# A change to a kernel

A Trainium2 kernel in Tile for eight cores. Each change is traced through the code before it is run; then its result is given, and at the end why.

## The inputs

From the reference program:

~~~python
kernel_name = 'mk_seq_preln_d1_jaxref_r8_150055'
~~~

The reference program's inputs, by name, type and shape, before any split over the cores:

~~~text
L0_attn_x: bfloat16 [16, 256, 128]
L0_attn_w_q: bfloat16 [128, 1024]
L0_attn_w_k: bfloat16 [128, 1024]
L0_attn_w_v: bfloat16 [128, 2048]
L0_attn_w_a: bfloat16 [128, 16]
L0_attn_w_b: bfloat16 [128, 16]
L0_attn_w_g: bfloat16 [128, 2048]
L0_attn_w_out: bfloat16 [2048, 128]
L0_attn_A_log: bfloat16 [16]
L0_attn_dt_bias: bfloat16 [16]
L0_attn_conv_q: bfloat16 [1024, 4]
L0_attn_conv_k: bfloat16 [1024, 4]
L0_attn_conv_v: bfloat16 [2048, 4]
L0_attn_norm_w: bfloat16 [128]
L0_ffn_gate_w: bfloat16 [8, 128]
L0_ffn_wg: bfloat16 [8, 128, 176]
L0_ffn_wu: bfloat16 [8, 128, 176]
L0_ffn_wd: bfloat16 [8, 176, 128]
L0_ffn_swg: bfloat16 [128, 352]
L0_ffn_swu: bfloat16 [128, 352]
L0_ffn_swd: bfloat16 [352, 128]
~~~

## The kernel

This version passes the check below. Parts that the changes do not touch are left out, as marked.

~~~python
import numpy as np
import ml_dtypes
import concourse.bass as bass
import concourse.tile as tile
from concourse import mybir
BF = mybir.dt.bfloat16
F32 = mybir.dt.float32
AF = mybir.ActivationFunctionType
OP = mybir.AluOpType
AX = mybir.AxisListType
DUMP = None
def input_shard_spec():
    return {"L0_attn_x": (("core_a", "core_b", "hbm"), None, None)}
def _consts():
    t = np.arange(128)
    same = (t[:, None] // 64) == (t[None, :] // 64)
    lo = t % 64
    i64 = np.arange(64)
    i32 = np.arange(32)
    q = t // 32
    parts = {}
    parts["ident"] = np.eye(128)
# ... lines 23 to 35 left out
    def lvl(b):
        rr, cc = r[:, None], i32[None, :]
        return (rr // (2 * b) == cc // (2 * b)) & ((rr // b) % 2 == 0) & ((cc // b) % 2 == 1)
# ... lines 39 to 47 left out
    return np.concatenate(cols, 1).astype(ml_dtypes.bfloat16), offs
def bc(ap, axis, n):
    a = ap.unsqueeze(axis)
    s = list(a.shape)
    s[axis] = n
    return a.broadcast_to(s)
def kernel(tc, ins, outs):
    body(tc, ins, outs)
def body(tc, ins, outs, single=False):
    nc = tc.nc
    V, S, P, T = nc.vector, nc.scalar, nc.gpsimd, nc.tensor
    x = ins["L0_attn_x"]
    out = outs[0]
    def dump(name, ap, shape, dt=F32):
        if single and DUMP is not None:
            DUMP(name, ap, shape, dt)
    nosync = mybir.DependencyInfo(mybir.DependencyClass.NoSync, mybir.DependencyReason.DATA)
    ph = {"load": None, "insts": []}
    def act_phase(name):
        ld = S.preload_act_table_set(name)
        for i in ph["insts"]:
            tc.add_manual_dep(ld.ins, i.ins.name, nosync, reason="act table phase")
        ph["load"], ph["insts"] = ld, [ld]
    def act(**kw):
        i = S.activation(**kw)
        tc.add_manual_dep(i.ins, ph["load"].ins.name, nosync, reason="act table phase")
        ph["insts"].append(i)
        return i
    from contextlib import ExitStack
    with ExitStack() as es:
        cp = es.enter_context(tc.tile_pool(name="const", bufs=1))
# ... lines 79 to 81 left out
        zp = esw.enter_context(tc.tile_pool(name="zero", bufs=1))
        wp2 = esw.enter_context(tc.tile_pool(name="work2", bufs=2))
        wp1 = esw.enter_context(tc.tile_pool(name="work1", bufs=1))
        _ctr = [0]
        def nm(pfx):
            _ctr[0] += 1
            return "%s_%d" % (pfx, _ctr[0])
        def ps2(shape, dt=F32):
            return pp2.tile(shape, dt, name=nm("p2"), tag="p2")
        def ps1(shape, dt=F32):
            return pp1.tile(shape, dt, name=nm("p1"), tag="p1")
        def w2(shape, dt, tag):
            return wp2.tile(shape, dt, name=nm(tag), tag=tag)
        def w1(shape, dt, tag):
            return wp1.tile(shape, dt, name=nm(tag), tag=tag)
        cur = [cp]
        def ct(shape, dt=BF, name=None):
            name = name or nm("c")
            return cur[0].tile(shape, dt, name=name, tag=name)
        es2 = ExitStack()
        ep = es2.enter_context(tc.tile_pool(name="early", bufs=1))
        ep2 = es2.enter_context(tc.tile_pool(name="early2", bufs=2))
        ep3 = es2.enter_context(tc.tile_pool(name="early3", bufs=3))
        def et(shape, dt, name):
            return ep.tile(shape, dt, name=name, tag=name)
        def e2(shape, dt, tag):
            return ep2.tile(shape, dt, name=nm(tag), tag=tag)
# ... lines 109 to 118 left out
        def C(k):
            o, n = offs[k]
            return cst[:, o:o + n]
# ... lines 122 to 133 left out
        for m2 in range(4):
            cq = ep3.tile([128, 2, 256, 4], BF, name=nm("cq"), tag="cq")
            for kq, k_ in enumerate("kq"):
                nc.sync.dma_start(out=cq[:, kq].rearrange("p c j -> p (c j)"), in_=convf[k_][m2 * 1024:(m2 + 1) * 1024].partition_broadcast(128))
            cqs.append(cq)
# ... lines 139 to 142 left out
        cvs = []
        for nb in range(4):
            cv = ep3.tile([128, 512, 4], BF, name=nm("cq"), tag="cq")
            nc.sync.dma_start(out=cv[:].rearrange("p c j -> p (c j)"), in_=convf["v"][nb * 2048:(nb + 1) * 2048].partition_broadcast(128))
            cvs.append(cv)
        zb = zp.tile([128, 2, 5, 16, 128], BF, name="zb", tag="zb")
        for s_ in range(2):
            for k_ in range(5):
                P.memset(zb[:, s_, k_].rearrange("p a b -> p (a b)").bitcast(F32), 0.0)
        epsln = ct([128, 1], F32, "epsln")
        V.memset(epsln[:], 1e-5)
        epsl2 = ct([128, 1], F32, "epsl2")
        V.memset(epsl2[:], 1e-6)
        act_phase("natural_log_exp_and_others")
        def layernorm(src, nme, cis):
            n = len(cis)
            mv = ct([128, n, 2], F32, "mv" + nme)
            for k_, ci in enumerate(cis):
                st = w2([128, 6], F32, "st")
                V.bn_stats(out=st[:], in_=src[:, ci, :])
                V.bn_aggr(out=mv[:, k_, :], in_=st[:])
            rs = ct([128, n], F32, "rs" + nme)
            lt = ct([128, n], F32, "lt" + nme)
            act(out=lt[:], in_=mv[:, :, 1], func=AF.Ln, bias=epsln[:])
            act(out=rs[:], in_=lt[:], func=AF.Exp, scale=-0.5)
            xn = ct([128, n, 128], BF, "xn" + nme)
            pt = ps1([128, n, 2, 64], BF)
            for k_, ci in enumerate(cis):
                V.tensor_scalar(out=xn[:, k_, :], in0=src[:, ci, :], scalar1=mv[:, k_, 0:1], scalar2=rs[:, k_:k_ + 1], op0=OP.subtract, op1=OP.mult)
                T.transpose(out=pt[:, k_].rearrange("p a b -> p (a b)"), in_=xn[:, k_, :], identity=C("ident"))
            return pt
        xTc = et([128, 8, 67], BF, "xTc")
        pt = layernorm(xs, "a", [0, 1, 2, 3])
        xT4 = xTc[:].rearrange("p (c h) t -> p c h t", h=2)
        V.memset(xTc[:, 0:2, 0:3], 0.0)
        V.tensor_copy(out=xT4[:, :, :, 3:67], in_=pt[:])
        for hf in range(2):
            V.tensor_copy(out=xT4[:, 1:4, hf, 0:3], in_=pt[:, 0:3, 1 - hf, 61:64])
        xj = et([128, 4, 8, 64], BF, "xj")
        for j in (3, 0, 1, 2):
            V.tensor_copy(out=xj[:, j], in_=xTc[:, :, j:j + 64])
        def xl(j, ci):
            return xj[:, j, 2 * ci:2 * ci + 2, :].rearrange("p a t -> p (a t)")
        pab = ps1([128, 4, 32])
        for ci in range(4):
            T.matmul(out=pab[:, ci, :], lhsT=xl(3, ci), rhs=wab[:], start=True, stop=True)
        dtf = ct([128, 16], F32, "dtf")
        V.tensor_copy(out=dtf[:], in_=dtb[:])
        Aex = ct([128, 16], F32, "Aex")
        act(out=Aex[:], in_=alog[:], func=AF.Exp)
        z = ct([128, 4, 16], F32, "z")
        V.tensor_tensor(out=z[:], in0=pab[:, :, 0:16], in1=bc(dtf[:], 1, 4), op=OP.add)
        az = ct([128, 4, 16], F32, "az")
        V.scalar_tensor_tensor(out=az[:], in0=z[:], scalar=-1.0, in1=z[:], op0=OP.mult, op1=OP.max)
        ez = ct([128, 4, 16], F32, "ez")
        act(out=ez[:], in_=az[:], func=AF.Exp, scale=-1.0)
        u = ct([128, 4, 16], F32, "u")
        V.tensor_scalar(out=u[:], in0=ez[:], scalar1=1.0, scalar2=None, op0=OP.add)
        lu = ct([128, 4, 16], F32, "lu")
        act(out=lu[:], in_=u[:], func=AF.Ln)
        nb_ = ct([128, 4, 16], F32, "nb_")
        V.tensor_scalar(out=nb_[:], in0=pab[:, :, 16:32], scalar1=-1.0, scalar2=80.0, op0=OP.mult, op1=OP.min)
        eb = ct([128, 4, 16], F32, "eb")
        act(out=eb[:], in_=nb_[:], func=AF.Exp)
        d0 = ct([128, 4, 16], F32, "d0")
        V.tensor_scalar(out=d0[:], in0=u[:], scalar1=1.0, scalar2=None, op0=OP.subtract)
        q0 = ct([128, 4, 16], F32, "q0")
        V.tensor_scalar(out=q0[:], in0=d0[:], scalar1=0.0, scalar2=None, op0=OP.is_equal)
        V.tensor_tensor(out=d0[:], in0=d0[:], in1=q0[:], op=OP.add)
        V.reciprocal(out=d0[:], in_=d0[:])
        V.tensor_tensor(out=lu[:], in0=lu[:], in1=q0[:], op=OP.add)
        V.tensor_tensor(out=lu[:], in0=lu[:], in1=d0[:], op=OP.mult)
        V.tensor_tensor(out=lu[:], in0=lu[:], in1=ez[:], op=OP.mult)
        V.scalar_tensor_tensor(out=lu[:], in0=z[:], scalar=0.0, in1=lu[:], op0=OP.max, op1=OP.add)
        g = ct([128, 4, 16], F32, "g")
        V.scalar_tensor_tensor(out=g[:], in0=lu[:], scalar=-1.0, in1=bc(Aex[:], 1, 4), op0=OP.mult, op1=OP.mult)
        ghl = ct([128, 2, 4, 16], BF, "ghl")
        V.tensor_copy(out=ghl[:, 0], in_=g[:])
        V.tensor_tensor(out=ghl[:, 1], in0=g[:], in1=ghl[:, 0], op=OP.subtract)
        beta = ct([128, 4, 16], F32, "beta")
        V.tensor_scalar(out=eb[:], in0=eb[:], scalar1=0.5, scalar2=0.5, op0=OP.mult, op1=OP.add)
        V.reciprocal(out=beta[:], in_=eb[:])
        Vt = ct([128, 4, 2048], BF, "Vt")
        Rs = []
        for ci in range(4):
            R = []
            for hl in range(2):
                r_ = Vt[:, ci, hl * 1024:(hl + 1) * 1024].rearrange("p (h i) -> p h i", i=64)
                (V if (ci, hl) in ((0, 1), (1, 1), (2, 1)) else P).tensor_tensor(out=r_, in0=bc(C("triC"), 1, 16), in1=bc(ghl[:, hl, ci, :], 2, 64), op=OP.mult)
                R.append(r_)
            Rs.append(R)
        act_phase("silu_and_others")
        qkT = ct([128, 8, 2, 8, 64], BF, "qkT")
        pn = ep_pn = pp1.tile([128, 4, 8, 2, 2], F32, name="pn", tag="p1")
        for mt in range(8):
            wj = ep3.tile([128, 4, 2, 128], BF, name=nm("wj"), tag="wj")
            V.tensor_tensor(out=wj[:], in0=bc(wqk[:, :, mt * 128:(mt + 1) * 128], 1, 4), in1=cqs[mt // 2][:, :, (mt % 2) * 128:(mt % 2) * 128 + 128, :].rearrange("p k c j -> p j k c"), op=OP.mult)
            pq = ps2([128, 2, 512])
            for kq in range(2):
                for j in range(4):
                    T.matmul(out=pq[:, kq], lhsT=wj[:, j, kq, :], rhs=xj[:, j], start=(j == 0), stop=(j == 3))
            act(out=qkT[:, mt].rearrange("p a s t -> p (a s t)"), in_=pq[:].rearrange("p a t -> p (a t)"), func=AF.Silu)
            sq = ep.tile([128, 2, 8, 64], BF, name=nm("sq"), tag="sq")
            V.tensor_tensor(out=sq[:], in0=qkT[:, mt], in1=qkT[:, mt], op=OP.mult)
            for ci in range(4):
                for kq in range(2):
                    T.matmul(out=pn[:, ci, mt, kq, :], lhsT=sq[:, kq, 2 * ci:2 * ci + 2, :].rearrange("p a t -> p (a t)"), rhs=cst[:, offs["half0"][0]:offs["half0"][0] + 256:128], start=True, stop=True)
        pG = ps1([128, 4, 64])
        for k_, (nme, nn) in enumerate((("inclU", 0), ("strict2", 1), ("half0", 2), ("half1", 3))):
# ... lines 252 to 256 left out
        ES = ct([128, 2, 4, 8], F32, "ES")
# ... lines 258 to 267 left out
        V.tensor_tensor(out=gam[:], in0=rk[:, 0], in1=rk[:, 0], op=OP.mult)
        gamn = ct([128, 4, 16], F32, "gamn")
        V.scalar_tensor_tensor(out=gamn[:], in0=gam[:], scalar=-1.0, in1=beta[:], op0=OP.mult, op1=OP.mult)
        V.tensor_tensor(out=gam[:], in0=gam[:], in1=beta[:], op=OP.mult)
        nre = ct([128, 4, 16], F32, "nre")
        V.scalar_tensor_tensor(out=nre[:], in0=rk[:, 0], scalar=-1.0, in1=eGt[:, 0], op0=OP.mult, op1=OP.mult)
        ev1 = ct([128, 1], F32, "ev1")
        V.tensor_copy(out=ev1[:], in_=C("even1"))
        rkie = ct([128, 4, 16], F32, "rkie")
        V.tensor_scalar(out=rkie[:], in0=rki[:], scalar1=ev1[:], scalar2=None, op0=OP.mult)
        sqs = ct([128, 4, 16], F32, "sqs")
        V.tensor_scalar(out=sqs[:], in0=rk[:, 1], scalar1=0.125, scalar2=None, op0=OP.mult)
        s2 = ct([128, 4, 16], F32, "s2")
        V.scalar_tensor_tensor(out=s2[:], in0=sqs[:], scalar=1.0 / 128, in1=sqs[:], op0=OP.mult, op1=OP.mult)
        D = ct([128, 4, 16, 64], BF, "D")
        EG = ct([128, 4, 2, 8, 64], BF, "EG")
        def decay(ci):
            R = Rs[ci]
            pd = ps2([128, 2, 8, 64])
            for hh in range(2):
                for hl in range(2):
                    T.matmul(out=pd[:, hh], lhsT=C("strict2"), rhs=R[hl][:, hh * 8:(hh + 1) * 8, :], start=(hl == 0), stop=False)
                T.matmul(out=pd[:, hh], lhsT=C("ident"), rhs=bc(C("negm"), 1, 8), start=False, stop=True)
            act(out=D[:, ci], in_=pd[:].rearrange("p a b i -> p (a b) i"), func=AF.Exp)
            if ci > 0:
                pe = ps2([128, 2, 8, 64])
                for hl in range(2):
                    for par in range(2):
                        for hf in range(2):
                            rows = slice(hf * 64, hf * 64 + 64)
                            T.matmul(out=pe[par * 64:(par + 1) * 64, hf], lhsT=C("half%d" % hf)[rows, 0:64], rhs=R[hl][rows, par::2, :], start=(hl == 0), stop=(hl == 1))
                act(out=EG[:, ci], in_=pe[:], func=AF.Exp)
        for ci in range(4):
            decay(ci)
        I = C("ident")
        WT, Kd = {}, {}
        def bd4(dst, src, off):
            for q in range(4):
                rows = slice(q * 32, q * 32 + 32)
                o = off(q)
                if q % 2:
                    S.copy(out=dst[rows, :, q * 32:q * 32 + 32], in_=src[rows, :, o:o + 32])
                else:
                    P.tensor_copy(out=dst[rows, :, q * 32:q * 32 + 32], in_=src[rows, :, o:o + 32])
        ST = {}
        recdone = set()
        def front(ci):
            T64 = w2([128, 16, 64], BF, "T64")
            V.tensor_tensor(out=T64[:], in0=D[:, ci], in1=bc(C("strictm"), 1, 16), op=OP.mult)
            P.tensor_tensor(out=T64[:], in0=T64[:], in1=bc(gamn[:, ci], 2, 64), op=OP.mult)
            Pc = w2([128, 16, 64], BF, "Pc")
            pk = ps1([128, 16, 64], BF)
            for mt in range(8):
                T.transpose(out=pk[:, 2 * mt:2 * mt + 2, :].rearrange("p a b -> p (a b)"), in_=qkT[:, mt, 0, 2 * ci:2 * ci + 2, :].rearrange("p a b -> p (a b)"), identity=I)
            kT = w1([128, 16, 64], BF, "kT")
            S.copy(out=kT[:], in_=pk[:])
            yield
            for hg in range(2):
                pkq = ps2([128, 2, 4, 2, 64])
                for m4 in range(4):
                    for par in range(2):
                        for hf in range(2):
                            mt = hg * 4 + m4
                            pr_ = slice(par * 64, par * 64 + 64)
                            T.matmul(out=pkq[hf * 64:hf * 64 + 64, par, m4], lhsT=qkT[pr_, mt, 0, 2 * ci + hf, :], rhs=qkT[pr_, mt, :, 2 * ci + hf, :], start=True, stop=True)
                hs = slice(hg * 8, hg * 8 + 8)
                V.tensor_tensor(out=T64[:, hs].rearrange("p (m r) i -> p r m i", r=2), in0=pkq[:, :, :, 0, :], in1=T64[:, hs].rearrange("p (m r) i -> p r m i", r=2), op=OP.mult)
                V.tensor_tensor(out=Pc[:, hs].rearrange("p (m r) i -> p r m i", r=2), in0=pkq[:, :, :, 1, :], in1=D[:, ci, hs].rearrange("p (m r) i -> p r m i", r=2), op=OP.mult)
                yield
            TT = w2([128, 16, 64], BF, "TT")
            V.transpose(out=TT[:].rearrange("p h i -> p (h i)"), in_=T64[:].rearrange("p h i -> p (h i)"))
            Kt = None
            if ci > 0:
                Kt = w2([128, 16, 64], BF, "Kt")
                P.tensor_tensor(out=Kt[:], in0=kT[:], in1=bc(nre[:, ci], 2, 64), op=OP.mult)
                for hf in range(2):
                    V.tensor_tensor(out=EG[:, ci, hf], in0=qkT[:, :, 1, 2 * ci + hf, :], in1=EG[:, ci, hf], op=OP.mult)
            if ci < 3:
                Kd[ci] = w2([128, 16, 64], BF, "Kd")
                P.tensor_tensor(out=Kd[ci][:], in0=kT[:], in1=bc(eGt[:, 1, ci], 2, 64), op=OP.mult)
            ST[ci] = (Pc, TT, Kt)
            yield
        def back(ci):
# ... lines 351 to 356 left out
            F = None
            for rnd in range(3):
# ... lines 359 to 362 left out
                F = w2([128, 16, 32], BF, "F")
# ... lines 364 to 367 left out
            def set_FT(F):
                FT = w2([128, 16, 32], BF, "FT")
                V.transpose(out=FT[:].rearrange("p h i -> p (h i)"), in_=F[:].rearrange("p h i -> p (h i)"))
                bd4(FTb, FT, lambda q: 0)
            for b in (4, 8, 16):
# ... lines 373 to 377 left out
                U = w2([128, 16, 32], BF, "U")
# ... lines 379 to 383 left out
                F = w2([128, 16, 32], BF, "F")
# ... lines 385 to 391 left out
            U = w2([128, 16, 32], BF, "U")
# ... lines 393 to 402 left out
            YV = w2([128, 16, 64], BF, "YV")
            V.tensor_tensor(out=YV[:, :, 0:32], in0=F[:], in1=bc(rkie[:, ci], 2, 32), op=OP.mult)
            V.tensor_tensor(out=YV[:, :, 32:64], in0=pf[:], in1=bc(rki[:, ci], 2, 32), op=OP.mult)
            for hf in range(2):
                rows = slice(hf * 64, hf * 64 + 64)
                P.tensor_copy(out=YVb[rows, :, hf * 64:hf * 64 + 64], in_=YV[rows])
            yield
            if ci > 0:
                pw = ps2([128, 2, 8, 64])
                for mt in range(8):
                    for par in range(2):
                        for hf in range(2):
                            rows = slice(hf * 64, hf * 64 + 64)
                            T.matmul(out=pw[par * 64:par * 64 + 64, hf, mt], lhsT=Kt[rows, 2 * mt + par, :], rhs=YV[rows, 2 * mt + par, :], start=True, stop=True)
                WT[ci] = w2([128, 2, 8, 64], BF, "WT")
                S.copy(out=WT[ci][:], in_=pw[:])
                yield
        SG = ct([128, 4, 2048], BF, "SG")
        def vg():
            act_phase("silu_and_others")
            for nb in range(4):
                cs = slice(nb * 512, nb * 512 + 512)
                wj = e2([128, 4, 512], BF, "wvj")
                for j2 in range(2):
                    V.tensor_tensor(out=wj[:, 2 * j2:2 * j2 + 2], in0=bc(wv[:, cs], 1, 2), in1=cvs[nb][:, :, 2 * j2:2 * j2 + 2].rearrange("p c j -> p j c"), op=OP.mult)
                for cp_ in range(2):
                    pv = ps2([128, 2, 512])
                    for k_ in range(2):
                        for j in range(4):
                            T.matmul(out=pv[:, k_], lhsT=xl(j, cp_ * 2 + k_), rhs=wj[:, j], start=(j == 0), stop=(j == 3))
                    act(out=Vt[:, 2 * cp_:2 * cp_ + 2, cs], in_=pv[:], func=AF.Silu)
                    pg = ps2([128, 2, 512])
                    for k_ in range(2):
                        T.matmul(out=pg[:, k_], lhsT=xl(3, cp_ * 2 + k_), rhs=wg_[:, cs], start=True, stop=True)
                    act(out=SG[:, 2 * cp_:2 * cp_ + 2, cs], in_=pg[:], func=AF.Silu)
                    yield
        x1 = ct([128, 4, 128], F32, "x1")
        Sst = [None, None]
        pools = {}
        def lw1(shape, dt, tag):
            return pools["l1"].tile(shape, dt, name=nm(tag), tag=tag)
        def l2(shape, dt, tag):
            return pools["l2"].tile(shape, dt, name=nm(tag), tag=tag)
        def rec(ci):
            s_ = ci % 2
            PTb, YVb = zb[:, s_, 3], zb[:, s_, 4]
            dl = l2([128, 16, 128], BF, "dl")
            y = SG[:, ci].rearrange("p (h d) -> p h d", d=128)
            oss = l2([128, 16], F32, "oss")
            for hg in range(2):
                hs = slice(hg * 8, hg * 8 + 8)
                pdl = ps2([128, 2, 4, 128])
                for m4 in range(4):
                    for par in range(2):
                        h = hg * 8 + m4 * 2 + par
                        T.matmul(out=pdl[:, par, m4], lhsT=YVb[:, h], rhs=Vt[:, ci, h * 128:(h + 1) * 128], start=(m4 == 0), stop=(ci == 0), skip_group_check=True)
                if ci > 0:
                    for m4 in range(4):
                        for par in range(2):
                            for hf in range(2):
                                b = hf ^ (ci & 1)
                                pr_ = slice(par * 64, par * 64 + 64)
                                T.matmul(out=pdl[hf * 64:hf * 64 + 64, par, m4], lhsT=WT[ci][pr_, hf, hg * 4 + m4, :], rhs=Sst[b][pr_, hg * 4 + m4, :], start=False, stop=True, skip_group_check=True)
                V.tensor_tensor(out=dl[:, hs].rearrange("p (m r) d -> p r m d", r=2), in0=pdl[:], in1=bc(gam[:, ci, hs].rearrange("p (m r) -> p r m", r=2), 3, 128), op=OP.mult)
                yield
            Sold = list(Sst)
            if ci < 3:
                for b in range(2):
                    hf = b ^ (ci & 1)
                    rows = slice(hf * 64, hf * 64 + 64)
                    pS = ps2([128, 8, 128])
                    for mt in range(8):
                        for par in range(2):
                            T.matmul(out=pS[par * 64:par * 64 + 64, mt], lhsT=Kd[ci][rows, 2 * mt + par, :], rhs=dl[rows, 2 * mt + par, :], start=True, stop=True)
                    Sn = l2([128, 8, 128], BF, "S%d" % b)
                    if ci == 0:
                        S.copy(out=Sn[:], in_=pS[:])
                    else:
                        sm = lw1([128, 8, 128], BF, "sm")
                        P.tensor_tensor(out=sm[:], in0=Sold[b][:], in1=bc(ES[:, hf, ci, :], 2, 128), op=OP.mult)
                        V.tensor_tensor(out=Sn[:], in0=pS[:], in1=sm[:], op=OP.add)
                    Sst[b] = Sn
                    yield
            yT = lw1([128, 16, 2, 64], BF, "yT")
            for hg in range(2):
                hs = slice(hg * 8, hg * 8 + 8)
                po = ps2([128, 2, 4, 128])
                for m4 in range(4):
                    for par in range(2):
                        h = hg * 8 + m4 * 2 + par
                        T.matmul(out=po[:, par, m4], lhsT=PTb[:, h], rhs=dl[:, h], start=(m4 == 0), stop=(ci == 0), skip_group_check=True)
                if ci > 0:
                    for m4 in range(4):
                        for par in range(2):
                            for hf in range(2):
                                b = hf ^ (ci & 1)
                                pr_ = slice(par * 64, par * 64 + 64)
                                T.matmul(out=po[hf * 64:hf * 64 + 64, par, m4], lhsT=EG[pr_, ci, hf, hg * 4 + m4, :], rhs=Sold[b][pr_, hg * 4 + m4, :], start=False, stop=True, skip_group_check=True)
                V.tensor_tensor(out=y[:, hs].rearrange("p (m r) d -> p r m d", r=2), in0=po[:], in1=y[:, hs].rearrange("p (m r) d -> p r m d", r=2), op=OP.mult)
                for par in range(2):
                    for m4 in range(4):
                        h = hg * 8 + m4 * 2 + par
                        scr = l2([128, 128], BF, "scr")
                        S.activation(out=scr[:], in_=po[:, par, m4], func=AF.Square, accum_out=oss[:, h:h + 1])
                yield
                fac = l2([128, 8], F32, "fac")
                V.tensor_tensor(out=fac[:], in0=oss[:, hs], in1=s2[:, ci, hs], op=OP.mult)
                act(out=fac[:], in_=fac[:], func=AF.Ln, bias=epsln[:])
                act(out=fac[:], in_=fac[:], func=AF.Exp, scale=-0.5)
                V.tensor_tensor(out=fac[:], in0=fac[:], in1=sqs[:, ci, hs], op=OP.mult)
                dg = l2([128, 8, 64], BF, "dg")
                P.tensor_tensor(out=dg[:], in0=bc(C("id64"), 1, 8), in1=bc(fac[:], 2, 64), op=OP.mult)
                pyT = ps2([128, 2, 8, 64])
                for hl in range(8):
                    for hf in range(2):
                        rows = slice(hf * 64, hf * 64 + 64)
                        T.matmul(out=pyT[:, hf, hl], lhsT=y[rows, hg * 8 + hl], rhs=dg[rows, hl], start=True, stop=True)
                S.copy(out=yT[:, hs].rearrange("p h f t -> p f h t"), in_=pyT[:])
                yield
            pa = ps1([128, 128])
            for h in range(16):
                T.matmul(out=pa[:], lhsT=yT[:, h].rearrange("p f t -> p (f t)"), rhs=wo[:, h], start=(h == 0), stop=(h == 15))
            V.tensor_tensor(out=x1[:, ci], in0=pa[:], in1=xs[:, ci], op=OP.add)
            recdone.add(ci)
        def run(*gens):
            gens = list(gens)
            while gens:
                for g_ in list(gens):
                    try:
                        next(g_)
                    except StopIteration:
                        gens.remove(g_)
        def seq(*gens):
            for g_ in gens:
                yield from g_
        vg_ = vg()
        def take(g_, n):
            for _ in range(n):
                next(g_, None)
                yield
        run(front(0), front(1), take(vg_, 3))
        b01 = [back(0), back(1)]
        run(*[take(g_, 7) for g_ in b01], take(vg_, 5))
        run(*b01, seq(front(2), front(3)))
        es2.close()
        lp1 = es.enter_context(tc.tile_pool(name="late1", bufs=1, reuse_waits="tile"))
        pools["l1"] = lp1
        pools["l2"] = es.enter_context(tc.tile_pool(name="late2", bufs=2, reuse_waits="tile"))
        cur[0] = lp1
        wo = lp1.tile([128, 16, 128], BF, name="wo", tag="wo")
        nc.sync.dma_start(out=wo[:], in_=ins["L0_attn_w_out"][:, :].rearrange("(h p) d -> p h d", p=128))
        nw = lp1.tile([128, 1], BF, name="nw", tag="nw")
        nc.sync.dma_start(out=nw[:], in_=ins["L0_attn_norm_w"][:].unsqueeze(1))
        nwf = lp1.tile([128, 1], F32, name="nwf", tag="nwf")
        V.tensor_copy(out=nwf[:], in_=nw[:])
        V.tensor_scalar(out=wo[:], in0=wo[:], scalar1=nwf[:], scalar2=None, op0=OP.mult)
        gw = ct([128, 8], BF, "gw")
        nc.sync.dma_start(out=gw[:], in_=ins["L0_ffn_gate_w"][:, :].rearrange("e d -> d e"), allow_slow_non_contiguous=True)
        fA, fR = {}, {}
        for nme, key in (("g", "L0_ffn_wg"), ("u", "L0_ffn_wu")):
# ... lines 563 to 578 left out
        swd = ct([128, 3, 128], BF, "swd")
        nc.sync.dma_start(out=swg[:], in_=ins["L0_ffn_swg"][:, :])
        nc.sync.dma_start(out=swu[:], in_=ins["L0_ffn_swu"][:, :])
        sd = ins["L0_ffn_swd"]
        nc.sync.dma_start(out=swd[:, 0:2, :], in_=sd[0:256, :].rearrange("(a p) d -> p a d", p=128))
        nc.sync.dma_start(out=swd[0:96, 2, :], in_=sd[256:352, :])
        act_phase("natural_log_exp_and_others")
        fin = ct([128, 4, 128], BF, "fin")
        FF = {}
        def ln2_gate(hb):
            cis = [2 * hb, 2 * hb + 1]
            pt2 = layernorm(x1, "b%d" % hb, cis)
            x2T = lp1.tile([128, 2, 128], BF, name=nm("x2T"), tag="x2T")
            V.tensor_copy(out=x2T[:], in_=pt2[:].rearrange("p c a b -> p c (a b)"))
            plg = ps1([128, 2, 8])
            for k_ in range(2):
                T.matmul(out=plg[:, k_], lhsT=x2T[:, k_], rhs=gw[:], start=True, stop=True)
            lg = l2([128, 2, 8], F32, "lg")
            V.tensor_copy(out=lg[:], in_=plg[:])
            m8 = l2([128, 2, 8], F32, "m8")
            for k_ in range(2):
                V.max(out=m8[:, k_], in_=lg[:, k_])
            msk = l2([128, 2, 8], F32, "msk")
            V.tensor_tensor(out=msk[:], in0=lg[:], in1=m8[:, :, 1:2].broadcast_to([128, 2, 8]), op=OP.is_ge)
            V.tensor_tensor(out=lg[:], in0=lg[:], in1=m8[:, :, 0:1].broadcast_to([128, 2, 8]), op=OP.subtract)
            act(out=lg[:], in_=lg[:], func=AF.Exp)
            Zs = l2([128, 2, 2], F32, "Zs")
            V.tensor_reduce(out=Zs[:, :, 0], in_=lg[:], axis=AX.X, op=OP.add)
            V.tensor_tensor(out=lg[:], in0=lg[:], in1=msk[:], op=OP.mult)
            V.tensor_reduce(out=Zs[:, :, 1], in_=lg[:], axis=AX.X, op=OP.add)
            V.scalar_tensor_tensor(out=Zs[:, :, 1], in0=Zs[:, :, 0], scalar=1e-20, in1=Zs[:, :, 1], op0=OP.mult, op1=OP.add)
            V.reciprocal(out=Zs[:, :, 1], in_=Zs[:, :, 1])
            wgt = l2([128, 2, 8], F32, "wgt")
            V.tensor_tensor(out=wgt[:], in0=lg[:], in1=Zs[:, :, 1:2].broadcast_to([128, 2, 8]), op=OP.mult)
            FF[hb] = (x2T, wgt)
        def ffn(hb):
            x2T, wgt = FF[hb]
            x2f = x2T[:].rearrange("p c t -> p (c t)")
            def glu(lg_, lu_, M, name):
                ph_ = ps1([128, 2, 256])
                T.matmul(out=ph_[:M, 0], lhsT=lg_, rhs=x2f, start=True, stop=True)
                T.matmul(out=ph_[:M, 1], lhsT=lu_, rhs=x2f, start=True, stop=True)
                sg = l2([128, 256], BF, "sg")
                act(out=sg[:M], in_=ph_[:M, 0], func=AF.Silu)
                hh = lp1.tile([128, 256], BF, name=nm(name), tag=name)
                V.tensor_tensor(out=hh[:M], in0=ph_[:M, 1], in1=sg[:M], op=OP.mult)
                return hh
            hS, hA, hR = [], [], []
            for e in range(8):
                hA.append(glu(fA["g"][:, e], fA["u"][:, e], 128, "hA%d" % e))
                yield
            for e in range(4):
                hR.append(glu(fR["g"][:, e].rearrange("p a b -> p (a b)"), fR["u"][:, e].rearrange("p a b -> p (a b)"), 128, "hR%d" % e))
                yield
            for k_ in range(3):
                M = 128 if k_ < 2 else 96
                hS.append(glu(swg[:, k_ * 128:k_ * 128 + M], swu[:, k_ * 128:k_ * 128 + M], M, "hS%d" % k_))
                yield
            for k2 in range(2):
                ci = 2 * hb + k2
                ts_ = slice(k2 * 128, k2 * 128 + 128)
                pe2 = ps2([128, 8, 128])
                for e in range(8):
                    T.matmul(out=pe2[:, e], lhsT=hA[e][:, ts_], rhs=fdA[:, e], start=True, stop=False)
                    T.matmul(out=pe2[:, e], lhsT=hR[e // 2][:, ts_], rhs=fdR[:, e], start=False, stop=True)
                mw = lw1([128, 8, 128], BF, "sm")
                V.tensor_tensor(out=mw[:], in0=pe2[:], in1=bc(wgt[:, k2], 2, 128), op=OP.mult)
                yield
                psh = ps1([128, 128])
                for k_ in range(3):
                    M = 128 if k_ < 2 else 96
                    T.matmul(out=psh[:], lhsT=hS[k_][:M, ts_], rhs=swd[:M, k_], start=(k_ == 0), stop=False)
                for e in range(8):
                    T.matmul(out=psh[:], lhsT=I, rhs=mw[:, e], start=False, stop=(e == 7))
                V.tensor_tensor(out=fin[:, ci], in0=psh[:], in1=x1[:, ci], op=OP.add)
                yield
        run(seq(rec(0), rec(1)), back(2), back(3))
        ln2_gate(0)
        run(rec(2))
        act_phase("silu_and_others")
        f0 = ffn(0)
        for _ in range(6):
            next(f0)
        run(f0)
        act_phase("natural_log_exp_and_others")
        run(rec(3))
        ln2_gate(1)
        act_phase("silu_and_others")
        run(ffn(1))
        def store(ci, every, nr):
            for hf in range(2):
                b = hf ^ (ci & 1)
                dst = out[b:(2 * nr if nr > 1 else b + 1):2, ci * 64:(ci + 1) * 64, :].rearrange("r p d -> p r d")
                nc.sync.dma_start(out=dst, in_=every[hf * 64:(hf + 1) * 64])
        if single:
            for ci in range(4):
                store(ci, fin[:, ci].unsqueeze(1), 1)
        else:
            qf = qkT[:].rearrange("p a b c d -> p (a b c d)")
            evs = [qf[:, k_ * 2048:(k_ + 1) * 2048].rearrange("p (r f) -> p r f", r=8) for k_ in range(2)]
# ... lines 679 to 687 left out
~~~

## The check

Each version is built for the chip and then run in the instruction-level simulator with its race detector on. The run must end, and the outputs must be finite and agree with the reference within bounds. A version can fail by a data race, a semaphore race, a deadlock, NaN or inf, wrong values, a read of memory that it has not written, or a refusal by the build. The simulator fills memory that was never written with NaN and refuses most reads of bytes that still belong to an earlier tile. Tile gives a tile its slot at its first write; tiles of one tag take their slots in the order in which the code first writes them, while other ready work may be reordered; a deadlock over slots is found when the kernel is built. The race detector takes semaphore waits and drains, with what follows from them, as order. Queue order serves between TensorE's matmuls and transposes, except in the row-tile case below; on another engine it does not order a compute instruction's write after an earlier compute instruction's read, whatever the distance. It also counts as data races, when nothing orders them, two engines on one PSUM bank and 32-partition quadrant, reads included; two matmuls from different row tiles of one tiling mode into one bank and quadrant; and two Pool instructions in which different Q7 cores both read or both write the same 16 partitions, the cores being counted from each operand's start partition. A wait on an engine's compute instruction covers its earlier compute instructions. Most reads of SBUF or PSUM bytes last written under another tensor's name are refused, padding included.

## Change 1, to the kernel above

~~~diff
--- before.py
+++ after.py
@@ -146,15 +146,27 @@
             nc.sync.dma_start(out=cv[:].rearrange("p c j -> p (c j)"), in_=convf["v"][nb * 2048:(nb + 1) * 2048].partition_broadcast(128))
             cvs.append(cv)
         zb = zp.tile([128, 2, 5, 16, 128], BF, name="zb", tag="zb")
-        for s_ in range(2):
+        def zero(s_):
             for k_ in range(5):
                 P.memset(zb[:, s_, k_].rearrange("p a b -> p (a b)").bitcast(F32), 0.0)
+        zero(0)
         epsln = ct([128, 1], F32, "epsln")
         V.memset(epsln[:], 1e-5)
         epsl2 = ct([128, 1], F32, "epsl2")
         V.memset(epsl2[:], 1e-6)
         act_phase("natural_log_exp_and_others")
-        def layernorm(src, nme, cis):
+        def newton(eng, x_, y_, t_):
+            eng.tensor_scalar(out=y_.bitcast(mybir.dt.int32), in0=x_.bitcast(mybir.dt.int32), scalar1=-0.5, scalar2=float(0x5F3759DF), op0=OP.mult, op1=OP.add)
+            for _ in range(2):
+                eng.tensor_tensor(out=t_, in0=y_, in1=y_, op=OP.mult)
+                if eng is V:
+                    V.scalar_tensor_tensor(out=t_, in0=t_, scalar=-0.5, in1=x_, op0=OP.mult, op1=OP.mult)
+                    V.scalar_tensor_tensor(out=y_, in0=t_, scalar=1.5, in1=y_, op0=OP.add, op1=OP.mult)
+                else:
+                    eng.tensor_tensor(out=t_, in0=t_, in1=x_, op=OP.mult)
+                    eng.tensor_scalar(out=t_, in0=t_, scalar1=-0.5, scalar2=1.5, op0=OP.mult, op1=OP.add)
+                    eng.tensor_tensor(out=y_, in0=y_, in1=t_, op=OP.mult)
+        def layernorm(src, nme, cis, tables=True):
             n = len(cis)
             mv = ct([128, n, 2], F32, "mv" + nme)
             for k_, ci in enumerate(cis):
@@ -163,8 +175,13 @@
                 V.bn_aggr(out=mv[:, k_, :], in_=st[:])
             rs = ct([128, n], F32, "rs" + nme)
             lt = ct([128, n], F32, "lt" + nme)
-            act(out=lt[:], in_=mv[:, :, 1], func=AF.Ln, bias=epsln[:])
-            act(out=rs[:], in_=lt[:], func=AF.Exp, scale=-0.5)
+            if tables:
+                act(out=lt[:], in_=mv[:, :, 1], func=AF.Ln, bias=epsln[:])
+                act(out=rs[:], in_=lt[:], func=AF.Exp, scale=-0.5)
+            else:
+                ve = ct([128, n], F32, "ve" + nme)
+                V.tensor_scalar(out=ve[:], in0=mv[:, :, 1], scalar1=1e-5, scalar2=None, op0=OP.add)
+                newton(V, ve[:], rs[:], lt[:])
             xn = ct([128, n, 128], BF, "xn" + nme)
             pt = ps1([128, n, 2, 64], BF)
             for k_, ci in enumerate(cis):
@@ -183,6 +200,8 @@
             V.tensor_copy(out=xj[:, j], in_=xTc[:, :, j:j + 64])
         def xl(j, ci):
             return xj[:, j, 2 * ci:2 * ci + 2, :].rearrange("p a t -> p (a t)")
+        hp = tc.high_priority(offset=400)
+        hp.__enter__()
         pab = ps1([128, 4, 32])
         for ci in range(4):
             T.matmul(out=pab[:, ci, :], lhsT=xl(3, ci), rhs=wab[:], start=True, stop=True)
@@ -219,18 +238,22 @@
         ghl = ct([128, 2, 4, 16], BF, "ghl")
         V.tensor_copy(out=ghl[:, 0], in_=g[:])
         V.tensor_tensor(out=ghl[:, 1], in0=g[:], in1=ghl[:, 0], op=OP.subtract)
+        hp.__exit__(None, None, None)
         beta = ct([128, 4, 16], F32, "beta")
         V.tensor_scalar(out=eb[:], in0=eb[:], scalar1=0.5, scalar2=0.5, op0=OP.mult, op1=OP.add)
         V.reciprocal(out=beta[:], in_=eb[:])
-        Vt = ct([128, 4, 2048], BF, "Vt")
+        D = ct([128, 4, 16, 64], BF, "D")
+        EG = ct([128, 4, 2, 8, 64], BF, "EG")
         Rs = []
         for ci in range(4):
             R = []
             for hl in range(2):
-                r_ = Vt[:, ci, hl * 1024:(hl + 1) * 1024].rearrange("p (h i) -> p h i", i=64)
-                (V if (ci, hl) in ((0, 1), (1, 1), (2, 1)) else P).tensor_tensor(out=r_, in0=bc(C("triC"), 1, 16), in1=bc(ghl[:, hl, ci, :], 2, 64), op=OP.mult)
+                r_ = D[:, ci] if hl == 0 else EG[:, ci].rearrange("p f m i -> p (f m) i")
+                P.tensor_tensor(out=r_, in0=bc(C("triC"), 1, 16), in1=bc(ghl[:, hl, ci, :], 2, 64), op=OP.mult)
                 R.append(r_)
             Rs.append(R)
+            if ci == 1:
+                zero(1)
         act_phase("silu_and_others")
         qkT = ct([128, 8, 2, 8, 64], BF, "qkT")
         pn = ep_pn = pp1.tile([128, 4, 8, 2, 2], F32, name="pn", tag="p1")
@@ -279,8 +302,6 @@
         V.tensor_scalar(out=sqs[:], in0=rk[:, 1], scalar1=0.125, scalar2=None, op0=OP.mult)
         s2 = ct([128, 4, 16], F32, "s2")
         V.scalar_tensor_tensor(out=s2[:], in0=sqs[:], scalar=1.0 / 128, in1=sqs[:], op0=OP.mult, op1=OP.mult)
-        D = ct([128, 4, 16, 64], BF, "D")
-        EG = ct([128, 4, 2, 8, 64], BF, "EG")
         def decay(ci):
             R = Rs[ci]
             pd = ps2([128, 2, 8, 64])
@@ -288,7 +309,6 @@
                 for hl in range(2):
                     T.matmul(out=pd[:, hh], lhsT=C("strict2"), rhs=R[hl][:, hh * 8:(hh + 1) * 8, :], start=(hl == 0), stop=False)
                 T.matmul(out=pd[:, hh], lhsT=C("ident"), rhs=bc(C("negm"), 1, 8), start=False, stop=True)
-            act(out=D[:, ci], in_=pd[:].rearrange("p a b i -> p (a b) i"), func=AF.Exp)
             if ci > 0:
                 pe = ps2([128, 2, 8, 64])
                 for hl in range(2):
@@ -296,9 +316,11 @@
                         for hf in range(2):
                             rows = slice(hf * 64, hf * 64 + 64)
                             T.matmul(out=pe[par * 64:(par + 1) * 64, hf], lhsT=C("half%d" % hf)[rows, 0:64], rhs=R[hl][rows, par::2, :], start=(hl == 0), stop=(hl == 1))
+            act(out=D[:, ci], in_=pd[:].rearrange("p a b i -> p (a b) i"), func=AF.Exp)
+            if ci > 0:
                 act(out=EG[:, ci], in_=pe[:], func=AF.Exp)
-        for ci in range(4):
-            decay(ci)
+        decay(0)
+        decay(1)
         I = C("ident")
         WT, Kd = {}, {}
         def bd4(dst, src, off):
@@ -417,6 +439,7 @@
                 WT[ci] = w2([128, 2, 8, 64], BF, "WT")
                 S.copy(out=WT[ci][:], in_=pw[:])
                 yield
+        Vt = ct([128, 4, 2048], BF, "Vt")
         SG = ct([128, 4, 2048], BF, "SG")
         def vg():
             act_phase("silu_and_others")
@@ -443,12 +466,11 @@
             return pools["l1"].tile(shape, dt, name=nm(tag), tag=tag)
         def l2(shape, dt, tag):
             return pools["l2"].tile(shape, dt, name=nm(tag), tag=tag)
-        def rec(ci):
+        RS = {}
+        def recA(ci):
             s_ = ci % 2
             PTb, YVb = zb[:, s_, 3], zb[:, s_, 4]
             dl = l2([128, 16, 128], BF, "dl")
-            y = SG[:, ci].rearrange("p (h d) -> p h d", d=128)
-            oss = l2([128, 16], F32, "oss")
             for hg in range(2):
                 hs = slice(hg * 8, hg * 8 + 8)
                 pdl = ps2([128, 2, 4, 128])
@@ -483,6 +505,13 @@
                         V.tensor_tensor(out=Sn[:], in0=pS[:], in1=sm[:], op=OP.add)
                     Sst[b] = Sn
                     yield
+            RS[ci] = (dl, Sold)
+        def recB(ci, eng):
+            s_ = ci % 2
+            PTb = zb[:, s_, 3]
+            dl, Sold = RS[ci]
+            y = SG[:, ci].rearrange("p (h d) -> p h d", d=128)
+            oss = l2([128, 16], F32, "oss")
             yT = lw1([128, 16, 2, 64], BF, "yT")
             for hg in range(2):
                 hs = slice(hg * 8, hg * 8 + 8)
@@ -505,13 +534,17 @@
                         scr = l2([128, 128], BF, "scr")
                         S.activation(out=scr[:], in_=po[:, par, m4], func=AF.Square, accum_out=oss[:, h:h + 1])
                 yield
-                fac = l2([128, 8], F32, "fac")
-                V.tensor_tensor(out=fac[:], in0=oss[:, hs], in1=s2[:, ci, hs], op=OP.mult)
-                act(out=fac[:], in_=fac[:], func=AF.Ln, bias=epsln[:])
-                act(out=fac[:], in_=fac[:], func=AF.Exp, scale=-0.5)
-                V.tensor_tensor(out=fac[:], in0=fac[:], in1=sqs[:, ci, hs], op=OP.mult)
+            recdone.add(ci)
+            fx, fac, ft = (l2([128, 16], F32, k_) for k_ in ("fx", "fac", "ft"))
+            eng.tensor_tensor(out=fx[:], in0=oss[:], in1=s2[:, ci], op=OP.mult)
+            eng.tensor_scalar(out=fx[:], in0=fx[:], scalar1=1e-5, scalar2=None, op0=OP.add)
+            newton(eng, fx[:], fac[:], ft[:])
+            eng.tensor_tensor(out=fac[:], in0=fac[:], in1=sqs[:, ci], op=OP.mult)
+            yield
+            for hg in range(2):
+                hs = slice(hg * 8, hg * 8 + 8)
                 dg = l2([128, 8, 64], BF, "dg")
-                P.tensor_tensor(out=dg[:], in0=bc(C("id64"), 1, 8), in1=bc(fac[:], 2, 64), op=OP.mult)
+                (V if (eng is V and hg == 1) else P).tensor_tensor(out=dg[:], in0=bc(C("id64"), 1, 8), in1=bc(fac[:, hs], 2, 64), op=OP.mult)
                 pyT = ps2([128, 2, 8, 64])
                 for hl in range(8):
                     for hf in range(2):
@@ -523,7 +556,7 @@
             for h in range(16):
                 T.matmul(out=pa[:], lhsT=yT[:, h].rearrange("p f t -> p (f t)"), rhs=wo[:, h], start=(h == 0), stop=(h == 15))
             V.tensor_tensor(out=x1[:, ci], in0=pa[:], in1=xs[:, ci], op=OP.add)
-            recdone.add(ci)
+            yield
         def run(*gens):
             gens = list(gens)
             while gens:
@@ -540,9 +573,14 @@
             for _ in range(n):
                 next(g_, None)
                 yield
-        run(front(0), front(1), take(vg_, 3))
+        def dec23():
+            decay(2)
+            yield
+            decay(3)
+            yield
+        run(front(0), front(1), seq(dec23(), take(vg_, 2)))
         b01 = [back(0), back(1)]
-        run(*[take(g_, 7) for g_ in b01], take(vg_, 5))
+        run(*[take(g_, 7) for g_ in b01], take(vg_, 9))
         run(*b01, seq(front(2), front(3)))
         es2.close()
         lp1 = es.enter_context(tc.tile_pool(name="late1", bufs=1, reuse_waits="tile"))
@@ -582,46 +620,51 @@
         sd = ins["L0_ffn_swd"]
         nc.sync.dma_start(out=swd[:, 0:2, :], in_=sd[0:256, :].rearrange("(a p) d -> p a d", p=128))
         nc.sync.dma_start(out=swd[0:96, 2, :], in_=sd[256:352, :])
-        act_phase("natural_log_exp_and_others")
         fin = ct([128, 4, 128], BF, "fin")
         FF = {}
-        def ln2_gate(hb):
-            cis = [2 * hb, 2 * hb + 1]
-            pt2 = layernorm(x1, "b%d" % hb, cis)
-            x2T = lp1.tile([128, 2, 128], BF, name=nm("x2T"), tag="x2T")
+        def ln2_gate(cis):
+            n = len(cis)
+            tag = "%d" % n
+            pt2 = layernorm(x1, "b%d" % cis[0], cis, tables=False)
+            x2T = l2([128, n, 128], BF, "x2T" + tag)
             V.tensor_copy(out=x2T[:], in_=pt2[:].rearrange("p c a b -> p c (a b)"))
-            plg = ps1([128, 2, 8])
-            for k_ in range(2):
+            plg = ps1([128, n, 8])
+            for k_ in range(n):
                 T.matmul(out=plg[:, k_], lhsT=x2T[:, k_], rhs=gw[:], start=True, stop=True)
-            lg = l2([128, 2, 8], F32, "lg")
+            yield
+            lg, th, msk, wgt = (l2([128, n, 8], F32, k_ + tag) for k_ in ("lg", "th", "msk", "wgt"))
+            m8 = l2([128, n, 8], F32, "m8" + tag)
             V.tensor_copy(out=lg[:], in_=plg[:])
-            m8 = l2([128, 2, 8], F32, "m8")
-            for k_ in range(2):
+            for k_ in range(n):
                 V.max(out=m8[:, k_], in_=lg[:, k_])
-            msk = l2([128, 2, 8], F32, "msk")
-            V.tensor_tensor(out=msk[:], in0=lg[:], in1=m8[:, :, 1:2].broadcast_to([128, 2, 8]), op=OP.is_ge)
-            V.tensor_tensor(out=lg[:], in0=lg[:], in1=m8[:, :, 0:1].broadcast_to([128, 2, 8]), op=OP.subtract)
-            act(out=lg[:], in_=lg[:], func=AF.Exp)
-            Zs = l2([128, 2, 2], F32, "Zs")
+            V.tensor_tensor(out=th[:], in0=lg[:], in1=m8[:, :, 0:1].broadcast_to([128, n, 8]), op=OP.subtract)
+            act(out=th[:], in_=th[:], func=AF.Tanh, scale=0.5)
+            V.tensor_tensor(out=msk[:], in0=lg[:], in1=m8[:, :, 1:2].broadcast_to([128, n, 8]), op=OP.is_ge)
+            V.tensor_scalar(out=lg[:], in0=th[:], scalar1=-1.0, scalar2=1.0, op0=OP.mult, op1=OP.add)
+            V.reciprocal(out=lg[:], in_=lg[:])
+            V.scalar_tensor_tensor(out=lg[:], in0=th[:], scalar=1.0, in1=lg[:], op0=OP.add, op1=OP.mult)
+            Zs = l2([128, n, 2], F32, "Zs" + tag)
             V.tensor_reduce(out=Zs[:, :, 0], in_=lg[:], axis=AX.X, op=OP.add)
             V.tensor_tensor(out=lg[:], in0=lg[:], in1=msk[:], op=OP.mult)
             V.tensor_reduce(out=Zs[:, :, 1], in_=lg[:], axis=AX.X, op=OP.add)
             V.scalar_tensor_tensor(out=Zs[:, :, 1], in0=Zs[:, :, 0], scalar=1e-20, in1=Zs[:, :, 1], op0=OP.mult, op1=OP.add)
             V.reciprocal(out=Zs[:, :, 1], in_=Zs[:, :, 1])
-            wgt = l2([128, 2, 8], F32, "wgt")
-            V.tensor_tensor(out=wgt[:], in0=lg[:], in1=Zs[:, :, 1:2].broadcast_to([128, 2, 8]), op=OP.mult)
-            FF[hb] = (x2T, wgt)
-        def ffn(hb):
-            x2T, wgt = FF[hb]
+            V.tensor_tensor(out=wgt[:], in0=lg[:], in1=Zs[:, :, 1:2].broadcast_to([128, n, 8]), op=OP.mult)
+            FF[cis[0]] = (x2T, wgt)
+            yield
+        def ffn(cis):
+            n = len(cis)
+            N = 128 * n
+            x2T, wgt = FF[cis[0]]
             x2f = x2T[:].rearrange("p c t -> p (c t)")
             def glu(lg_, lu_, M, name):
-                ph_ = ps1([128, 2, 256])
+                ph_ = ps1([128, 2, N])
                 T.matmul(out=ph_[:M, 0], lhsT=lg_, rhs=x2f, start=True, stop=True)
                 T.matmul(out=ph_[:M, 1], lhsT=lu_, rhs=x2f, start=True, stop=True)
                 sg = l2([128, 256], BF, "sg")
-                act(out=sg[:M], in_=ph_[:M, 0], func=AF.Silu)
+                act(out=sg[:M, :N], in_=ph_[:M, 0], func=AF.Silu)
                 hh = lp1.tile([128, 256], BF, name=nm(name), tag=name)
-                V.tensor_tensor(out=hh[:M], in0=ph_[:M, 1], in1=sg[:M], op=OP.mult)
+                V.tensor_tensor(out=hh[:M, :N], in0=ph_[:M, 1], in1=sg[:M, :N], op=OP.mult)
                 return hh
             hS, hA, hR = [], [], []
             for e in range(8):
@@ -634,8 +677,7 @@
                 M = 128 if k_ < 2 else 96
                 hS.append(glu(swg[:, k_ * 128:k_ * 128 + M], swu[:, k_ * 128:k_ * 128 + M], M, "hS%d" % k_))
                 yield
-            for k2 in range(2):
-                ci = 2 * hb + k2
+            for k2, ci in enumerate(cis):
                 ts_ = slice(k2 * 128, k2 * 128 + 128)
                 pe2 = ps2([128, 8, 128])
                 for e in range(8):
@@ -652,19 +694,13 @@
                     T.matmul(out=psh[:], lhsT=I, rhs=mw[:, e], start=False, stop=(e == 7))
                 V.tensor_tensor(out=fin[:, ci], in0=psh[:], in1=x1[:, ci], op=OP.add)
                 yield
-        run(seq(rec(0), rec(1)), back(2), back(3))
-        ln2_gate(0)
-        run(rec(2))
-        act_phase("silu_and_others")
-        f0 = ffn(0)
-        for _ in range(6):
-            next(f0)
-        run(f0)
-        act_phase("natural_log_exp_and_others")
-        run(rec(3))
-        ln2_gate(1)
-        act_phase("silu_and_others")
-        run(ffn(1))
+        def call(f, *a):
+            yield from f(*a)
+        run(seq(recA(0), recA(1), recB(0, P), recB(1, P)), back(2), back(3))
+        run(seq(recA(2), recA(3)), seq(ln2_gate([0, 1])))
+        run(seq(recB(2, P), call(ln2_gate, [2])), call(ffn, [0, 1]))
+        run(seq(recB(3, V), call(ln2_gate, [3])), call(ffn, [2]))
+        run(ffn([3]))
         def store(ci, every, nr):
             for hf in range(2):
                 b = hf ^ (ci & 1)
~~~

### Trace

**Step 1. The hunks.**
- `zero(s_)`: the two halves of `zb` are cleared at two places, half 1 inside the `Rs` loop.
- `newton(eng, ...)`: inverse square root by integer view, on Vector or Pool; `layernorm` gains `tables` and a tile `ve`.
- `tc.high_priority(offset=400)` around the pab-to-ghl chain.
- `D`, `EG` are created earlier; the `Rs` products go into them instead of `Vt`, all on Pool. `Vt` is created later.
- `decay`: the `D` Exp moves behind the pe matmuls; only decay 0 and 1 run up front, 2 and 3 in `dec23`.
- `rec` splits into `recA` (dl, states) and `recB` (po, norm, projection); `recdone.add` moves; tags fx, fac, ft.
- `take` counts become 2 and 9.
- `ln2_gate` becomes a generator over `cis`, with Tanh instead of Exp; `ffn` takes `cis` and width N; the late schedule is new.

**Step 2. Clearing zb.** Can a back write into half 1 precede its memset? `zero(1)` is emitted when `ci == 1` in the `Rs` loop, long before `b01 = [back(0), back(1)]`. Each of the ten memsets is still issued once. Tile orders the later writes after them.

**Step 3. R inside D and EG.** Does an Exp overwrite an R that a matmul still needs? For ci=0, `R[0]` is `D[:, 0]` and `R[1]` is `EG[:, 0]`. The pd matmuls read both, then `act(out=D[:, ci], ...)` writes D. There is no pe, and EG[:, 0] is not read as a decay by the printed lines, since front's product is under `if ci > 0`. For ci=1, pd reads R, then the eight pe matmuls read `R[hl][rows, par::2, :]`, then D and EG are written. That is why the D Exp moved: in its old place it would have destroyed R[0] before pe. ci=2 and 3 repeat this. Shapes: EG[:, ci] is [128,2,8,64], flattened to 16x64, as D[:, ci]. The write-after-read across engines is Tile's to order. Closed by the new position of the D Exp.

**Step 4. PSUM slots in decay.** pd and pe are now live together, each 2x8x64x4 = 4 KiB, two banks. With one p2 slot this would lock: pe waits for pd, whose Exp waits for the pe reads. The slot count of pp2 is in lines left out. Two slots take four of eight banks, so the requirement is modest. The printed lines show no cycle with two: pe's matmuls need only R and constants, and earlier pkq tiles are drained by V products whose inputs are already produced. Not settled further.

**Step 5. Decay 2 and 3, and table phases.** Round 1 emits front(0), front(1), decay(2); round 2 emits decay(3); round 3 starts `vg_`, whose first line is `act_phase("silu_and_others")`. So all decay Exps precede the Silu load in code and are tied to the current phase load, the new load depending on them. front(2) reads `D[:, 2]` two runs later. No load depends on a later Exp, so no loop of manual edges arises.

**Step 6. vg counts.** vg yields 4 x 2 = 8 times. `take(vg_, 2)` plus `take(vg_, 9)` gives 11 calls, with `next(g_, None)` absorbing the surplus. Every Vt and SG write of vg, and every early-pool read, is emitted before `es2.close()`. Vt no longer holds R, so no old reader remains.

**Step 7. High priority.** Can the raised chain take a p1 slot out of order? pab follows layernorm's pt in code, and first writes in a tag keep code order. The inputs of the pab matmuls, xj and wab, do not depend on the chain. Its Ln and Exp hang on the natural_log_exp load emitted earlier. Closed.

**Step 8. newton arithmetic.** Does an int32 view with scalar -0.5 work? The Trainium skill's VectorE page says integers are converted to fp32 and that immediates are fp32. For x=1, bits 1065353216: times -0.5 plus 1597463007 is about 1064786399, rounded by at most 64 units, and inside int32. The seed is good to about 3.4%; one iteration leaves 0.18%, two leave 5e-6, far below bf16 rounding. x is positive: variance plus 1e-5, or a square sum times s2 plus 1e-5. The Vector form computes ((t*-0.5)*x + 1.5)*y, the Pool form the same. The skill does not spell out Pool's tensor_scalar on int32; its elementwise path is stated as fp32. All operands are SBUF and start at partition 0, so each Q7 core keeps its own partitions.

**Step 9. recA and recB slots.** dl has two slots: dl0 and dl1 in the first late run, read by recB(0), recB(1); dl2 and dl3 follow in the second run, after those reads. S0 and S1 have two slots: recA(0) writes state 0, recA(1) state 1, and recA(2) puts state 2 over state 0. The last reader of state 0 is recB(1) through `Sold`, emitted before. recB(2) reads state 1, recB(3) state 2, and recA(3) writes none. The two-slot count is exactly enough.

**Step 10. zb reuse.** back(2) rewrites half 0. `recdone.add(ci)` now stands after both hg passes of po, the last PTb reads; YVb was read in recA. The waiting line in back is left out; a loop over `recdone` still gets its entry, since recA(0), recA(1), recB(0) do not depend on back(2). Moving the mark earlier does not expose a PTb read.

**Step 11. Old Kd wait.** Kd[2] needs Kd[0]'s slot, freed by recA(0)'s pS matmuls. kT of front(3) waits for it, holding pk's p1 slot. Does recA(0) need a later p1 tile? It reads Vt, YVb, gam and Kd[0], and of PSUM it uses only ps2; pa sits in recB. No cycle. WT[3] replaces WT[1], whose reader recA(1) is emitted before recB(1) marks done.

**Step 12. Normalisation.** oss columns 0 to 15 are all written by the Squares before fx reads `oss[:]`. The y halves are finished before pyT. dg's `fac[:, hs]` is [128,8], as before. yT has one slot and recB calls are sequential. Closed.

**Step 13. Gate.** With a = lg - max <= 0 and t = tanh(a/2), (1+t)/(1-t) = exp(a); the divisor lies in [1,2]. msk is taken before lg is overwritten. Absolute error is about 1e-7 on a weight sum of at least 1. Whether Tanh and Square sit in the Silu set is not said; the skill says that a pass places a load before activations needing one.

**Step 14. Ordering and widths.** ln2_gate([0,1]) follows recB(0), recB(1); ln2_gate([2]) and ([3]) follow their recB in one seq. FF keys 0, 2, 3 are set a run before each ffn reads them. For n=1, N=128: hh[:M, :128] is written and ts_ is 0:128, so unwritten columns stay unread; `swd` and M=96 agree. plg stays in p1 across a yield, but its V copy depends on nothing emitted by ffn. Tags carry n, so shapes do not mix. Space growth is small: mainly x2T, the fac-like tiles and the gate tiles whose tags carry n; the total cannot be formed.

**Step 15. Forecast.** No fault follows from the printed lines. The riskiest access is R living in the bytes of D and EG, closed by the D Exp standing after the pe matmuls; the state slots close by recB(1) being emitted before recA(2). What remains is the unseen p2 slot count and the act-table handling of Tanh. The version is expected to pass.

Verdict before the run: it passes the check (chance of passing: 83 in 100).

### Result

The version passed the check.

## Why change 1 passed

A near version read memory that it had not written, or went out of bounds:

~~~text
concourse.bass_interp.WorkerFailure: Worker process crashed during simulation: 1 (exit code 1), 2 (exit code 1), 3 (exit code 1), 4 (exit code 1), 5 (exit code 1), 6 (exit code 1), 7 (exit code 1), 8 (exit code 1)
Worker 1 raised RuntimeError: Attempt to read data for sbuf tensor Vt_508 (id: 80) accessed memory that's uninitialized
(The other workers' errors are in this exception's `raised`, and on stderr.)
~~~

From that version to this one:

~~~diff
--- before.py
+++ after.py
@@ -581,5 +581,5 @@
         run(front(0), front(1), seq(dec23(), take(vg_, 2)))
         b01 = [back(0), back(1)]
-        run(*[take(g_, 7) for g_ in b01], take(vg_, 5))
+        run(*[take(g_, 7) for g_ in b01], take(vg_, 9))
         run(*b01, seq(front(2), front(3)))
         es2.close()
~~~

The count of `next` calls on `vg_` is where it could most easily have broken. `vg` has 4 × 2 = 8 yields, and each step writes one pair of blocks in `Vt` and `SG`. No later printed line advances `vg_`. The kernel before gave it `take(vg_, 3)` and `take(vg_, 5)`: exactly 8. Change 1 puts `dec23()` ahead and keeps only `take(vg_, 2)`, so the second call must supply at least 6. `take(vg_, 9)` does: 11 calls, with `next(g_, None)` absorbing the surplus.

The near version has 2 + 5 = 7 calls. `vg` then stops at nb = 3, cp_ = 0, and `Vt[:, 2:4, 1536:2048]` and the same `SG` block are never written. Its message says that tensor `Vt_508` "accessed memory that's uninitialized". Only the last `take` line differs, so the missing eighth step is the cause. The message does not name the reader; likely it is `recA(2)`, whose `rhs=Vt[:, ci, h * 128:(h + 1) * 128]` reaches column 1536 at h = 12.

Moving the R products to `D` and `EG` also left `vg` as the only printed writer of `Vt`. The deciding rule comes from the code and the message: each block needs its writer issued before the read.

The trace in hindsight. Step 6 decided the point that the near run tests: 8 yields against 2 + 9 = 11 calls, the surplus absorbed. It did not note that six calls are the least the second `take` may make. Step 3 closed the reuse of `D` and `EG` by the `D` Exp standing after the pe matmuls, and step 9 the two state slots. Steps 4, 10 and 11 rested partly on left-out lines: the slot counts of `p2` and `p1`, and the waiting line in `back`. The build settles that no slot deadlock arises, and the pass in the simulator that `newton` and the Tanh gate stay within the bounds. That pass settles nothing about the chip.

To carry over. Where a change puts other work in front of a generator that is driven by fixed counts, add up all `next` calls against its yields, and check that the last block is written before its reader is issued.
